# Convolutional channel attention, then patch-matching motif terms, for two images

A Trainium2 kernel in raw Bass, and a series of changes to it. Each change is traced through the code, then its result is given.

`build` runs `attention`, `motif_grams` and `motif_terms` for each of two images, with `prepare` once before the first, and each stage gives every engine its own program inside `nc.Block()`. In `motif_grams` the vector engine normalises `img`, scalar and pool split it into high and low half-precision parts in `split`, and the tensor engine transposes them. Scalar and vector copy the transposes into `turned_hi` and `turned_lo`, from which the tensor engine accumulates Gram blocks that are then used to choose neighbour patches. `motif_terms` gathers the chosen rows into four-slot buffers `near` and `near2` and walks 72 steps of slab and tap, with products on vector, rounding on scalar and sums in PSUM. Inside a block, order across engines comes from counted semaphores such as `lo_done`, `out_hi`, `chunk_done` and `prod_v`.

## The inputs

The reference program's inputs, by name, type and shape:

~~~text
x: float32 [2, 128, 128, 96]
L0_conv_w_qkv: float32 [1, 1, 96, 288]
L0_conv_b_qkv: float32 [288]
L0_conv_w_dw: float32 [3, 3, 1, 288]
L0_conv_b_dw: float32 [288]
L0_conv_temperature: float32 [1, 4, 1, 1]
L0_conv_w_out: float32 [1, 1, 96, 96]
L0_conv_b_out: float32 [96]
~~~

## The kernel

This version passes the check below. Parts that the changes do not touch are left out, as marked.

~~~python
from contextlib import ExitStack
import concourse.bass as bass
from concourse import mybir
ALU = mybir.AluOpType
ACT = mybir.ActivationFunctionType
X = mybir.AxisListType.X
F32 = mybir.dt.float32
F16 = mybir.dt.float16
BF16 = mybir.dt.bfloat16
I32 = mybir.dt.int32
U32 = mybir.dt.uint32
P = 128
B, H, W, C = 2, 128, 128, 96
HEADS = 4
HC = C // HEADS
CV = C + 1
GN = 32
GC = C // GN
TAPS = [(dy, dx) for dy in range(3) for dx in range(3)]
WSCALE = 1024.0
PLANE = W * C
MG = 16
MC = 8
KK = 9
MR = MC * KK
HM, WM = W - 2, C - 2
ROUND = 1.5 * 2.0 ** 23
BIG = 1.0e30
TWO_ONES = 0x3C003C00
PADW = W + 2
XCR = C + 6
QROWS = 32
NQ = H // QROWS
CK = 3 * MC
CW = 5 * CK
SLAB = 16
SLABS = H // SLAB
def first_row(i):
    return max(SLAB * i - 2, 0)
# ... lines 40 to 86 left out
STACKS, STACKS_C = 4, 9
# ... lines 88 to 99 left out
def prepare(nc, k, ins, x, img):
    with ExitStack() as ctx:
        sb = lambda n, s, d: ctx.enter_context(nc.sbuf_tensor(n, s, d))
        sem = lambda n: ctx.enter_context(nc.semaphore(n))
# ... lines 104 to 111 left out
        ps_wv = ctx.enter_context(nc.psum_tensor("ps_wv", [C, 2, 512], F32))
# ... lines 113 to 119 left out
        def _(sp):
            sp.dma_start(w_aug[0:C, :], ins["w_qkv"].rearrange("a b c o -> (a b c) o")).then_inc(weights_in, 16)
            sp.dma_start(w_aug[C:CV, :], ins["b_qkv"].rearrange("(a o) -> a o", a=1)).then_inc(weights_in, 16)
            w_dw = ins["w_dw"].rearrange("a b c o -> c (a b o)")
            sp.dma_start(dw_all[0:C].rearrange("p t o -> p (t o)"), w_dw.to_broadcast([C, KK * 3 * C])
                         ).then_inc(weights_in, 16)
            sp.dma_start(dw_all[C:CV].rearrange("p t o -> p (t o)"), w_dw).then_inc(weights_in, 16)
            sp.dma_start(b_dw[C:CV, :], ins["b_dw"].rearrange("(a o) -> a o", a=1)).then_inc(weights_in, 16)
            sp.dma_start(k["w_out"][:, :], ins["w_out"].rearrange("a b c o -> (a b c) o")).then_inc(weights_in, 16)
            sp.dma_start(k["b_out"][C:CV, :], ins["b_out"].rearrange("(a o) -> a o", a=1)).then_inc(weights_in, 16)
            for h in range(HEADS):
                sp.dma_start(k["temp"][HC * h:HC * h + HC, :],
                             ins["temperature"].rearrange("a h b c -> (a b c) h")[:, h:h + 1]
                             .to_broadcast([HC, 1])).then_inc(weights_in, 16)
            for q in range(NQ):
                sp.dma_start(img[:, QROWS * q:QROWS * (q + 1), :], x[0][:, QROWS * q:QROWS * (q + 1), :]
                             ).then_inc(x_in[q], 16)
            sp.wait_ge(split, 1)
            stack_weights(sp, wqk_hi, wqk_lo, k["wa"], k["wb"], k["wc"], stacked, stacked_c)
            sp.wait_ge(stacked, 16 * STACKS)
            sp.wait_ge(stacked_c, 16 * STACKS_C)
        @block.gpsimd
        def _(pool):
            nc.gpsimd.memset(k["ident"][:, :], 0.0)
            nc.gpsimd.memset(k["same_head"][:, :], 0.0)
            nc.gpsimd.memset(k["order3"][:], 0.0)
            nc.gpsimd.memset(k["same_block"][:, :], 1.0)
            nc.gpsimd.memset(k["group_planes"][:, :], 1.0)
            nc.gpsimd.memset(k["mean_ones"][:, :], 1.0 / P)
            nc.gpsimd.memset(k["zeros"][:, :], 0.0)
            nc.gpsimd.memset(k["eps"][:, :], 1e-5)
            nc.gpsimd.memset(k["plus_round"][:, :], ROUND)
            nc.gpsimd.memset(k["minus_round"][:, :], -ROUND)
            nc.gpsimd.iota(plane_i[:, :], [[0, 1]], base=0, channel_multiplier=1)
            nc.gpsimd.iota(iota_i[:, :], [[1, 32]], base=0, channel_multiplier=0).then_inc(zeroed, 1)
            pool.wait_ge(zeroed, 1)
            nc.gpsimd.affine_select(k["ident"][:, :], k["ident"][:, :], [[-1, P]], ALU.not_equal, 1.0,
                                    base=0, channel_multiplier=1)
            for j in range(3):
                nc.gpsimd.affine_select(k["order3"][:, j, :], k["order3"][:, j, :], [[-1, MC], [-MC, 3], [-3 * MC, 3]],
                                        ALU.not_equal, 1.0, base=-3 * MC * j, channel_multiplier=1)
            nc.gpsimd.affine_select(k["same_head"][:, :], k["same_head"][:, :], [[-HC, HEADS], [0, HC]],
                                    ALU.is_ge, -BIG, base=0, channel_multiplier=1)
            nc.gpsimd.affine_select(k["same_block"][:, :], k["same_block"][:, :], [[-MC, KK], [0, MC]],
                                    ALU.is_ge, 0.0, base=0, channel_multiplier=1)
            nc.gpsimd.affine_select(k["group_planes"][:, :], k["group_planes"][:, :], [[1, P]],
                                    ALU.is_ge, 0.0, base=0, channel_multiplier=-MC).then_inc(zeroed, 1)
            pool.wait_ge(zeroed, 2)
            nc.gpsimd.affine_select(k["group_planes"][:, :], k["group_planes"][:, :], [[-1, P]],
                                    ALU.is_ge, 0.0, base=MC - 1, channel_multiplier=MC)
            nc.gpsimd.affine_select(k["same_head"][:, :], k["same_head"][:, :], [[HC, HEADS], [0, HC]],
                                    ALU.is_ge, -BIG, base=HC - 1, channel_multiplier=-1)
            nc.gpsimd.affine_select(k["same_block"][:, :], k["same_block"][:, :], [[MC, KK], [0, MC]],
                                    ALU.is_ge, 0.0, base=MC - 1, channel_multiplier=-1).then_inc(pooled, 1)
        @block.vector
        def _(dve):
# ... lines 176 to 210 left out
            nc.vector.scalar_tensor_tensor(wqk_lo[:], w_full[:, :, 0:2 * C], WSCALE, wqk_hi[:], ALU.mult,
                                           ALU.subtract).then_inc(split, 1)
            dve.wait_ge(turned, 1)
            nc.vector.tensor_copy(k["wv_t"][:, 0:5, :], ps_wv[:, 0, 0:5 * CV].rearrange("p (t c) -> p t c", c=CV))
# ... lines 215 to 220 left out
        def _(act):
            act.wait_ge(made, 1)
            nc.scalar.activation(wqk_hi[:], w_full[:, :, 0:2 * C], ACT.Copy, scale=WSCALE).then_inc(rounded, 1)
        @block.tensor
        def _(pe):
            pe.wait_ge(pooled, 1)
            pe.wait_ge(made, 1)
            for t in range(KK):
                last = nc.tensor.transpose(ps_wv[:, t // 5, (t % 5) * CV:(t % 5) * CV + CV],
                                           w_full[:, t, 2 * C:3 * C], k["ident"][0:CV, 0:CV])
            last.then_inc(turned, 1)
ATT_SEMS = ("stat_ready", "stat_summed", "stat_rooted", "a_dve", "padded", "ones_made", "ones_in", "turned",
# ... lines 233 to 236 left out
def attention(nc, b, k, x, img, x1_dram, x1_out, sems):
    UNITS = H // 4
    PAIRS = H // 2
    TOP = 12
    MOVES = 6
    with ExitStack() as ctx:
        sb = lambda n, s, d: ctx.enter_context(nc.sbuf_tensor(f"{n}{b}", s, d))
        psum = lambda n, s: ctx.enter_context(nc.psum_tensor(f"{n}{b}", s, F32))
# ... lines 245 to 280 left out
        def _(sp):
            def load_rows(u, s, first=False):
                if b == 0:
                    return
                if not first:
                    sp.wait_ge(turned, u - 1)
                sp.dma_start(img[:, bass.ds(u * 4, 4), :], x[b][:, bass.ds(u * 4, 4), :]
                             ).then_inc(rows_ready[s], 16)
# ... lines 289 to 299 left out
            load_rows(1, 1, True)
            def shift_ones(first, end, sem_):
                for j in range(1, 6):
                    sp.dma_start(flat(xc[C + j:C + j + 1])[:, first:end],
                                 flat(xc[C:C + 1])[:, first + j % 3:end + j % 3]).then_inc(sem_, 16)
            sp.wait_ge(ones_made, 3)
            shift_ones(0, TOP * PADW - 2, ones_in)
# ... lines 307 to 320 left out
            for q in range(NQ):
                sp.wait_ge(evac, (q + 1) * (QROWS // 4))
                rows = slice(QROWS * q, QROWS * q + QROWS)
                sp.dma_start(x1_dram[:, QROWS * C * q:QROWS * C * (q + 1)],
                             img[:, rows, :].rearrange("p a c -> p (a c)")).then_inc(x1_out, 16)
        @block.gpsimd
        def _(pool):
            pool.wait_ge(stat_ready, 2)
            nc.gpsimd.memset(low[:].rearrange("p s y x -> p (s y x)").bitcast(U32), 0).then_inc(ones_made, 1)
            pool.wait_ge(ones_made, 1)
            def ones(first, end, made):
                nc.gpsimd.memset(flat(xc[C:CV])[:, first * PADW:end * PADW].bitcast(U32), TWO_ONES
                                 ).then_inc(ones_made, 1)
                pool.wait_ge(ones_made, made + 1)
                border = xc[C:CV, 0, :] if first == 0 else xc[C:CV, H + 1, :]
                nc.gpsimd.memset(border, 0.0)
                rows = slice(max(first, 1), min(end, H + 1))
                for col in (0, W + 1):
                    last = nc.gpsimd.memset(xc[C:CV, rows, col:col + 1], 0.0)
                last.then_inc(ones_made, 1)
            ones(0, TOP, 1)
            pool.wait_ge(ones_made, 3)
            for t, n in ((xa, P), (xb, P), (xc, C)):
                for row in (0, H + 1):
                    last = nc.gpsimd.memset(t[0:n, row, :], 0.0)
            for col in (0, W + 1):
                last = nc.gpsimd.memset(xa[0:C, 1:H + 1, col:col + 1], 0.0)
            nc.gpsimd.memset(sq_sum[:, :], 0.0).then_inc(padded, 1)
            pool.wait_ge(padded, 1)
            ones(TOP, H + 2, 3)
            def add_squares(u, s, first=False):
                pool.wait_ge(sq_made, u + 1)
                if not first:
                    pool.wait_ge(sq_added, u)
                nc.gpsimd.tensor_tensor(sq_sum[:, :], sq_sum[:, :], squares[:, s, :], ALU.add
                                        ).then_inc(sq_added, 1)
            pool.wait_ge(ones_made, 5)
            add_squares(0, 0, True)
            add_squares(1, 1)
            with pool.Fori(1, PAIRS // 2) as i:
                for s in range(2):
                    add_squares(i * 2 + s, s)
        @block.vector
        def _(dve):
# ... lines 365 to 371 left out
            dve.wait_ge(ones_made, 1)
            def norm(u, s, first=False):
                dve.wait_ge(turned, u + 1)
                if not first:
                    dve.wait_ge(hi_done, u - 1)
                    dve.wait_ge(lo_done, u - 1)
                nc.vector.tensor_scalar(z[:, s, :], ps_w[0:C, s, :], mom_t[:, 0:1], mom_t[:, 1:2], ALU.subtract,
                                        ALU.mult).then_inc(normed, 1)
            def low_part(u, s, first=False):
                dve.wait_ge(hi_done, u + 1)
                if not first:
# ... lines 383 to 401 left out
            for u in range(PAIRS - 4, PAIRS):
                qk_low(u, u % 2)
            dve.wait_ge(gram_out, 1)
            g = lambda j: gram[:, j * C:j * C + C]
            c.then_wait(nc.vector.tensor_tensor(sc[:, :], g(0), g(1), ALU.add))
            c.then_wait(nc.vector.tensor_tensor(sc[:, :], sc[:, :], g(2), ALU.add))
            dve.wait_ge(att_act, 1)
            c.then_wait(nc.vector.tensor_scalar(small[:, 2:4], small[:, 2:4], 1e-12 * WSCALE, None, ALU.max))
            c.then_wait(nc.vector.reciprocal(small[:, 4:6], small[:, 2:4]))
            nc.vector.tensor_scalar(sc[:, :], sc[:, :], small[:, 4:5], None, ALU.mult)
# ... lines 412 to 416 left out
            c.then_wait(nc.vector.tensor_reduce(small[:, 7:8], sc[:, :], X, ALU.max))
            c.then_wait(nc.vector.tensor_scalar(small[:, 8:9], small[:, 7:8], -1.0, None, ALU.mult))
            dve.sem_inc(att, 1)
            dve.wait_ge(att_act, 2)
            c.then_wait(nc.vector.reciprocal(small[:, 10:11], small[:, 9:10]))
            c.then_wait(nc.vector.tensor_scalar(probs[:, :], probs[:, :], small[:, 10:11], None, ALU.mult))
            dve.sem_inc(att, 1)
            dve.wait_ge(att_act, 4)
# ... lines 425 to 434 left out
            PER = QROWS // 4
# ... lines 436 to 490 left out
        def _(pe):
            def turn(u, s, first=False):
                if b > 0:
                    pe.wait_ge(rows_ready[s], (u - s) * 8 + 16)
                if not first:
                    pe.wait_ge(normed, u - 1)
                for r in range(4):
                    last = nc.tensor.transpose(ps_w[0:C, s, r * W:r * W + W], img[:, 4 * u + r, :], k["ident"][:, :])
                last.then_inc(turned, 1)
            def conv(bank, y, rows, wa, wb, wc, n, sem_):
# ... lines 501 to 509 left out
                last.then_inc(sem_, 1)
            def conv_qk(u, s, first=False):
                if not first:
                    pe.wait_ge(qk_lo, u - 1)
# ... lines 514 to 581 left out
            last.then_inc(att_pe, 1)
            def conv_out(u, s, first=False):
                if not first:
                    pe.wait_ge(evac, u - 1)
                conv(ps[s], u * 4, 4, wfa, wfb, wfc, C, outs)
# ... lines 587 to 600 left out
                             skip_group_check=True).then_inc(outs, 1)
            conv_out(1, 1, True)
            for u in range(2, UNITS):
                conv_out(u, u % 2)
GRAM_SEMS = ("m_ready", "m_summed", "m_rooted", "m_dve", "m_cleared", "m_normed", "m_hi", "m_lo", "turned_h", "turned_l",
             "out_h", "out_l", "chunk_done", "f_out", "grams_out", "post_pe", "post_act", "picks", "picks_spread",
             "pick_pe", "grams_out2", "next_in", "next_stats")
def motif_grams(nc, b, k, img, x_after, f_dram, x1_out, att_sems, sems):
    CHUNK = 24
    COLS = CHUNK + 2
    PIECE = 12
    PIECES = C // PIECE
    UNITS = C // 2
    PER_PIECE = PIECE // 2
    PER_CHUNK = CHUNK // 2
    BLOCKS = 31
    XP = W + 2
    TCOLS = MG * COLS * CK
    LAG = 2
    with ExitStack() as ctx:
        sb = lambda n, s, d: ctx.enter_context(nc.sbuf_tensor(f"{n}{b}", s, d))
        split = [sb(f"split{s}_", [P, 2, XP, PIECE], F16) for s in range(2)]
        turned_hi = [sb(f"turned_hi{s}_", [P, TCOLS + 8], F16) for s in range(2)]
        turned_lo = [sb(f"turned_lo{s}_", [P, TCOLS + 8], F16) for s in range(2)]
        x_next = sb("x_next", [P, QROWS, C], F32) if x_after is not None else None
        part = sb("m_part", [P, 4, GN], F32)
        mom = sb("m_mom", [P, 2, GN], F32)
        g_half = sb("g_half", [CW, MG, CW], F32)
        g_turn = sb("g_turn", [MR, MG, MR], F32)
        g_all = sb("g_all", [MR, MG, MR], F32)
        blk = sb("blk", [MR, MG, MC], F32)
# ... lines 632 to 637 left out
        block_picks = sb("block_picks", [MG, 3, KK], F32)
        both = sb("both", [P, 2, 3, KK], F32)
        bank = [ctx.enter_context(nc.psum_tensor(f"ps_m{j}_{b}", [P, 512], F32)) for j in range(8)]
        acc, ps_hi, ps_lo = bank[0:4], bank[4:6], bank[6:8]
        ps_s, ps_t, ps_a = bank[7], bank[4:7], bank[0:2]
        (ready, summed, rooted, own, cleared, normed, hi_done, lo_done, turn_hi, turn_lo, out_hi, out_lo, chunk_done,
         f_out, gram_out, post_pe, post_act, picks, picks_spread, pick_pe, gram_out2, next_in,
         next_stats) = (sems[n] for n in GRAM_SEMS)
        PER = 6
        sums = lambda: ps_s[:, 0:2 * GN].rearrange("p (a g) -> p a g", g=GN)
        piece = lambda j: img[:, :, PIECE * j:PIECE * j + PIECE]
        half = lambda j, h: split[j % 2][:, h, 0:W, :]
        six = lambda t: t[:].bitcast(F16)[0:HM, 0:6 * P].rearrange("p (j g c) -> p j g c", g=MG, c=MC)
        def columns(t, col):
            v = t[0:HM, 0:TCOLS].rearrange("p (g j c) -> p j g c", g=MG, c=MC)
            return v[:, 3 * col:3 * col + 6]
        def places(u):
            q = min(u // PER_CHUNK, C // CHUNK - 1)
            at = [(q, 2 * u - CHUNK * q)]
            return ([(q - 1, CHUNK)] if u == PER_CHUNK * q and q > 0 else []) + at
        block = ctx.enter_context(nc.Block())
        @block.sync
        def _(sp):
            if b + 1 < B:
                for s_ in att_sems.values():
                    sp.sem_clear(s_)
            def load_next(q):
                if x_after is not None:
                    if q > 0:
                        sp.wait_ge(next_stats, q)
                    sp.dma_start(x_next[:], x_after[:, QROWS * q:QROWS * q + QROWS, :]).then_inc(next_in, 16)
            for q in range(NQ):
                load_next(q)
            sp.wait_ge(normed, PIECES)
            for q in range(NQ):
                rows = slice(QROWS * q, QROWS * q + QROWS)
                sp.dma_start(f_dram[:, QROWS * C * q:QROWS * C * (q + 1)],
                             img[:, rows, :].rearrange("p a c -> p (a c)")).then_inc(f_out, 16)
            sp.wait_ge(f_out, 16 * NQ)
        @block.gpsimd
        def _(pool):
            for s in range(2):
                nc.gpsimd.memset(split[s][:, :, W:XP, :].rearrange("p h x c -> p h (x c)"), 0.0).then_inc(cleared, 1)
                nc.gpsimd.memset(turned_hi[s][0:HM, TCOLS:TCOLS + MC], 0.0).then_inc(cleared, 1)
            for j in range(PIECES):
                pool.wait_ge(hi_done, j + 1)
                nc.gpsimd.tensor_tensor(half(j, 1), piece(j), half(j, 0), ALU.subtract).then_inc(lo_done, 1)
        @block.scalar
        def _(act):
            group_stats_root(nc, act, k, sums(), mom, summed, rooted)
            def high(j):
                act.wait_ge(normed, j + 1)
                if j >= 2:
                    act.wait_ge(turn_lo, PER_PIECE * (j - 1))
                nc.scalar.activation(half(j, 0), piece(j), ACT.Copy).then_inc(hi_done, 1)
            def out(u):
                act.wait_ge(turn_hi, u + 1)
                for q, col in places(u):
                    if q >= 2:
                        act.wait_ge(chunk_done, q - 1)
                    last = nc.scalar.activation(columns(turned_hi[q % 2], col), six(ps_hi[u % 2]), ACT.Copy)
                last.then_inc(out_hi, 1)
            high(0)
            high(1)
            for u in range(UNITS):
                out(u)
                if u % PER_PIECE == PER_PIECE - 1 and u // PER_PIECE + 2 < PIECES:
                    high(u // PER_PIECE + 2)
            for j in (0, 2):
                act.wait_ge(chunk_done, C // CHUNK + j // 2)
                nc.scalar.activation(g_half[:, 4 * j:4 * j + 4, :], acc[j][0:CW, 0:4 * CW]
                                     .rearrange("p (g r) -> p g r", r=CW), ACT.Copy
                                     ).then_inc(gram_out2 if j == 2 else gram_out, 1)
            for j in range(3):
                n = min(PER, MG - PER * j)
                act.wait_ge(post_pe, j + 1)
                nc.scalar.activation(g_turn[:, PER * j:PER * j + n, :],
                                     ps_t[j][0:MR, 0:n * MR].rearrange("p (g r) -> p g r", r=MR),
                                     ACT.Copy).then_inc(post_act, 1)
        @block.tensor
        def _(pe):
            group_stats_sums(nc, pe, k, part, sums(), ready, summed)
            for j in range(4):
                nc.tensor.matmul(acc[j][:, 0:4 * CW], k["zeros"][:, 0:P], k["zeros"][:, 0:4 * CW], start=True,
                                 stop=False, skip_group_check=True)
            def turn(u):
                if u == 0:
                    pe.wait_ge(cleared, 4)
                if u % PER_PIECE == 0:
                    pe.wait_ge(hi_done, u // PER_PIECE + 1)
                    pe.wait_ge(lo_done, u // PER_PIECE + 1)
                for h, ps, out_, done in ((0, ps_hi, out_hi, turn_hi), (1, ps_lo, out_lo, turn_lo)):
                    if u >= 2:
                        pe.wait_ge(out_, u - 1)
                    for j in range(6):
                        c_, ki = 2 * u + j // 3, j % 3
                        last = nc.tensor.transpose(ps[u % 2][:].bitcast(F16)[:, P * j:P * j + P],
                                                   split[(u // PER_PIECE) % 2][:, h, ki:ki + W, c_ % PIECE],
                                                   k["ident16"][:, :])
                    last.then_inc(done, 1)
# ... lines 738 to 740 left out
            def gram(m, groups=range(MG)):
# ... lines 742 to 744 left out
                pe.wait_ge(out_hi, first_need(m) + 1)
                pe.wait_ge(out_lo, first_need(m) + 1)
                for g in groups:
                    a = (g * COLS + at) * CK
                    for t in (turned_hi[s], turned_lo[s]):
                        last = nc.tensor.matmul(acc[g // 4][:, CW * (g % 4):CW * (g % 4) + CW],
                                                turned_hi[s][0:HM, a:a + P], t[0:HM, a:a + CW], start=False, stop=False,
                                                skip_group_check=True)
                if m % 8 == 7 or m == BLOCKS - 1:
                    last.then_inc(chunk_done, 1)
                return m
            def last_column():
                pe.wait_ge(out_hi, UNITS)
                pe.wait_ge(out_lo, UNITS)
                for j in range(3):
                    nc.tensor.matmul(ps_t[j][0:MR, 0:PER * MR], k["zeros"][:, 0:MR], k["zeros"][:, 0:PER * MR],
                                     start=True, stop=False, skip_group_check=True)
                for g in range(MG):
                    a = (g * COLS + WM - 1 - (C - CHUNK)) * CK
                    out = ps_t[g // PER][0:MR, (g % PER) * MR:(g % PER) * MR + MR]
                    for t in (turned_hi[1], turned_lo[1]):
                        nc.tensor.matmul(out.rearrange("r (p i j) -> r p i j", i=3, j=3), t[0:HM, a:a + MR],
                                         turned_hi[1][0:HM, a:a + MR].rearrange("x (j i p) -> x p i j", i=3, j=3),
                                         start=False, stop=False, skip_group_check=True)
            m = 0
            for u in range(UNITS):
                turn(u)
                while m < BLOCKS and first_need(m) <= u - LAG:
                    gram(m)
# ... lines 774 to 778 left out
            for g in range(MG):
                if g in (0, 8):
                    pe.wait_ge(gram_out if g == 0 else gram_out2, 2)
                for j in range(3):
                    last = nc.tensor.matmul(ps_t[g // PER][0:MR, (g % PER) * MR:(g % PER) * MR + MR],
                                            g_half[:, g, CK * j:CK * j + MR], k["order3"][:, j, :],
                                            start=False, stop=(j == 2), skip_group_check=True)
                if g % PER == PER - 1 or g == MG - 1:
                    last.then_inc(post_pe, 1)
            order = k["order3"][0:MR, 0, :]
            for g in range(MG):
                if g % PER == 0:
                    pe.wait_ge(post_act, g // PER + 1)
                out = ps_t[g // PER][0:MR, (g % PER) * MR:(g % PER) * MR + MR]
                nc.tensor.matmul(out, g_turn[:, g, :], order, start=True, stop=False)
                last = nc.tensor.matmul(out, order, g_turn[:, g, :], start=False, stop=True)
                if g % PER == PER - 1 or g == MG - 1:
                    last.then_inc(post_pe, 1)
            nc.tensor.matmul(ps_a[0][0:MR, 0:MG * MC], k["ident"][0:MR, 0:MR],
                             k["own_big"][:].rearrange("p g d -> p (g d)"), start=True, stop=False)
            pe.wait_ge(pick_pe, 1)
            nc.tensor.matmul(ps_a[0][0:MR, 0:MG * MC], k["same_block"][:, :],
                             tmp[:].rearrange("p g d -> p (g d)"), start=False, stop=True).then_inc(post_pe, 1)
            pe.wait_ge(pick_pe, 2)
            nc.tensor.transpose(ps_a[1][0:MG, 0:MR], mn[:, :], k["ident"][0:MR, 0:MR]).then_inc(post_pe, 1)
            pe.wait_ge(picks, 1)
            nc.tensor.matmul(ps_s[:, 0:3 * KK], k["group_planes"][:, :],
                             block_picks[:].rearrange("g v j -> g (v j)"), start=True, stop=True
                             ).then_inc(picks_spread, 1)
        @block.vector
        def _(dve):
            c = Count(dve, own)
            group_stats(nc, dve, c, k["stats"], k["dev"], part, sums(), mom, ready, summed, rooted)
            def norm(j):
                for g in range(PIECE // GC * j, PIECE // GC * (j + 1)):
                    fg = img[:, :, GC * g:GC * g + GC]
                    last = nc.vector.tensor_scalar(fg, fg, mom[:, 0, g:g + 1], mom[:, 1, g:g + 1], ALU.subtract,
                                                   ALU.mult)
                last.then_inc(normed, 1)
            def out(u):
                dve.wait_ge(turn_lo, u + 1)
                for q, col in places(u):
                    if q >= 2:
                        dve.wait_ge(chunk_done, q - 1)
                    last = nc.vector.tensor_scalar(columns(turned_lo[q % 2], col), six(ps_lo[u % 2]), 2.0, None,
                                                   ALU.mult)
                last.then_inc(out_lo, 1)
            def next_share(u):
                q, first = u // PER_CHUNK, GN * (u % PER_CHUNK) // PER_CHUNK
                if x_after is not None:
                    if u % PER_CHUNK == 0:
                        dve.wait_ge(next_in, 16 * (q + 1))
                    last = chunk_stats(nc, x_next, 0, k["stats"], q, range(first, GN * (u % PER_CHUNK + 1) // PER_CHUNK))
                    if u % PER_CHUNK == PER_CHUNK - 1:
                        last.then_inc(next_stats, 1)
            dve.wait_ge(x1_out, 16 * NQ)
            norm(0)
            norm(1)
            for u in range(UNITS):
                if u % PER_PIECE == 0 and u // PER_PIECE + 2 < PIECES:
                    norm(u // PER_PIECE + 2)
                out(u)
                next_share(u)
            for j in (1, 3):
                dve.wait_ge(chunk_done, C // CHUNK + j // 2)
                nc.vector.tensor_copy(g_half[:, 4 * j:4 * j + 4, :], acc[j][0:CW, 0:4 * CW]
                                      .rearrange("p (g r) -> p g r", r=CW)).then_inc(gram_out2 if j == 3 else gram_out, 1)
            for j in range(3):
                n = min(PER, MG - PER * j)
                third = slice(PER * j, PER * j + n)
                dve.wait_ge(post_pe, 3 + j + 1)
                c.then_wait(nc.vector.tensor_tensor(
                    g_all[:, third, :], ps_t[j][0:MR, 0:n * MR].rearrange("p (g r) -> p g r", r=MR),
# ... lines 852 to 858 left out
            dve.sem_inc(pick_pe, 1)
            dve.wait_ge(post_pe, 7)
            c.then_wait(nc.vector.scalar_tensor_tensor(
                d2[:], blk[:], -2.0, ps_a[0][0:MR, 0:MG * MC].rearrange("p (g d) -> p g d", d=MC), ALU.mult, ALU.add))
# ... lines 863 to 867 left out
            dve.sem_inc(pick_pe, 1)
            dve.wait_ge(post_pe, 8)
            c.then_wait(nc.vector.tensor_copy(nnt[:, :], ps_a[1][0:MG, 0:MR]))
            u, ge, ku, kui, t1, t2 = (sel[:, j, :] for j in range(6))
# ... lines 872 to 879 left out
            c.then_wait(nc.vector.tensor_tensor(t1, u, jj_less, ALU.subtract))
            c.then_wait(nc.vector.tensor_scalar(ge, t1, 0.0, None, ALU.is_ge))
            c.then_wait(nc.vector.tensor_scalar(t1, t1, float(KK), None, ALU.add))
            c.then_wait(nc.vector.scalar_tensor_tensor(ku, ge, -float(KK), t1, ALU.mult, ALU.add))
            c.then_wait(nc.vector.scalar_tensor_tensor(cu, ge, -1.0, jj, ALU.add, ALU.add))
            c.then_wait(nc.vector.tensor_scalar(t1, ku, 3.0, None, ALU.is_ge))
            c.then_wait(nc.vector.tensor_scalar(t2, ku, 6.0, None, ALU.is_ge))
            c.then_wait(nc.vector.tensor_tensor(kui, t1, t2, ALU.add))
            c.then_wait(nc.vector.scalar_tensor_tensor(in_plane, kui, float(C - 3), ku, ALU.mult, ALU.add))
            dve.sem_inc(picks, 1)
            dve.wait_ge(picks_spread, 1)
            c.then_wait(nc.vector.tensor_tensor(
                both[:], ps_s[:, 0:3 * KK].rearrange("p (v j) -> p v j", j=KK)
# ... lines 893 to 895 left out
def motif_terms(nc, b, k, x, f_dram, x1_dram, out, gram_sems):
    R = SLAB
    N = SLABS
    SLOTS = 4
    NR = R + 2
    BR = 4
    PRODS, RNDS = 4, 3
    with ExitStack() as ctx:
        sb = lambda n, s, d: ctx.enter_context(nc.sbuf_tensor(f"{n}{b}", s, d))
        sem = lambda n: ctx.enter_context(nc.semaphore(f"{n}{b}"))
        near = sb("near", [P, SLOTS, NR * C], F32)
        near2 = sb("near2", [P, SLOTS, NR * C], F32)
        fc = sb("fc", [P, SLOTS, R * C], F32)
        x1c = sb("x1c", [P, SLOTS, R * C], F32)
        prod = sb("prod", [P, PRODS, R, WM], F32)
        rnd_m = sb("rnd_m", [P, 2, R, WM], F32)
        rnd = sb("rnd", [P, RNDS, R, WM], F32)
        over = sb("over", [P, 2, R, WM], BF16)
        offset = sb("offset", [P, 2], F32)
        scale = sb("scale", [P, KK], F32)
        index = sb("index", [P, 2, N], I32)
        acc = [ctx.enter_context(nc.psum_tensor(f"acc{s}_{b}", [P, R // BR, 512], F32)) for s in range(2)]
        (own, scaled, indexed, edged, prod_v, prod_p, rm_done, rnd_done, over_done, acc_done, out_ready,
         fold) = (
            sem(n) for n in ("t_dve", "scaled", "indexed", "edged", "prod_v", "prod_p", "rm_done",
                             "rnd_done", "over_done", "acc_done", "out_ready", "fold"))
        stored, near_in, near2_in, fc_in, x1_in = ([sem(f"{n}{j}_") for j in range(SLOTS)]
                                                   for n in ("stored", "near_in", "near2_in", "fc_in", "x1_in"))
        moved = [sem(f"moved{s}_") for s in range(2)]
        steps = [(2 * m + s, sh) for m in range(N // 2) for sh in range(KK) for s in range(2)]
        number = {st: n for n, st in enumerate(steps)}
        on_pool = [False for i, sh in steps]
        after = {i: number[(i, KK - 1)] + 1 for i in range(N)}
        last_row = lambda i: min(R * i + R - 1, HM - 1)
        def product_made(eng, n):
            eng.wait_ge(prod_p if on_pool[n] else prod_v, sum(p == on_pool[n] for p in on_pool[:n + 1]))
        def product_inputs(eng, n):
            i, sh = steps[n]
            s = i % SLOTS
            if sh == 0:
                eng.wait_ge(near_in[s], 16 * (i // SLOTS + 1))
                eng.wait_ge(fc_in[s], 16 * (i // SLOTS + 1))
                eng.wait_ge(edged, 2 if i == N - 1 else 1)
            else:
                eng.wait_ge(moved[i % 2], 16 * (8 * (i // 2) + sh))
            if n >= PRODS:
                eng.wait_ge(over_done, n - PRODS + 1)
# ... lines 943 to 951 left out
        out_p = out[b].rearrange("y x c -> y (x c)")
        block = ctx.enter_context(nc.Block())
        @block.sync
        def _(sp):
            def load_rows(dst, src, i, sem_):
                sp.dma_start(dst[:, i % SLOTS, :], src[:, R * i * C:(R * i + R) * C]).then_inc(sem_[i % SLOTS], 16)
            def store(i):
                sp.wait_ge(out_ready, i + 1)
                sp.dma_start(out_p[:, R * i * C:(R * i + R) * C], x1c[:, i % SLOTS, :]
                             ).then_inc(stored[i % SLOTS], 16)
            if b + 1 < B:
                for s_ in gram_sems.values():
                    sp.sem_clear(s_)
            for i in range(2):
                load_rows(fc, f_dram, i, fc_in)
            for n, (i, sh) in enumerate(steps):
# ... lines 968 to 976 left out
                        product_made(sp, number[(i - 2, KK - 2)])
                        if b == 1:
                            sp.wait_ge(fold, i - 1)
                    load_rows(fc, f_dram, i + 2, fc_in)
                if i >= 2 and sh == 2:
                    store(i - 2)
                if sh == 2 and i < 2:
                    load_rows(x1c, x1_dram, i, x1_in)
                if sh == 4 and i + 2 < N:
                    if i >= 2:
                        sp.wait_ge(stored[(i + 2) % SLOTS], 16 * ((i + 2) // SLOTS))
                    load_rows(x1c, x1_dram, i + 2, x1_in)
            for i in range(N - 2, N):
                store(i)
            for j in range(SLOTS):
                sp.wait_ge(stored[j], 16 * (N // SLOTS))
        @block.gpsimd
        def _(pool):
            def gather(i, second):
                s = i % SLOTS
                pool.indirect_dma_start(
                    (near2 if second else near)[:, s, run(i)], None, f_dram.rearrange("y (e o) -> (y e) o", o=1),
                    bass.IndirectOffsetOnAxis(ap=index[:, second, i:i + 1], axis=0)
                ).then_inc((near2_in if second else near_in)[s], 16)
            nc.gpsimd.memset(near[:, 0, 0:2 * C], 0.0).then_inc(edged, 1)
            pool.wait_ge(indexed, 1)
            for second in range(2):
                gather(0, second)
                gather(1, second)
            for n, (i, sh) in enumerate(steps):
                if sh in (1, 3) and i + 2 < N:
                    product_made(pool, n)
                    if sh == 1 and i + 2 == N - 1:
                        nc.gpsimd.memset(near[:, (i + 2) % SLOTS, R * C:NR * C], 0.0).then_inc(edged, 1)
                    gather(i + 2, sh // 2)
                if on_pool[n]:
                    product_inputs(pool, n)
                    product(nc.gpsimd, n).then_inc(prod_p, 1)
        @block.vector
        def _(dve):
# ... lines 1017 to 1020 left out
            nc.vector.tensor_tensor(index[:], offset[:, :].unsqueeze(2).to_broadcast([P, 2, N]),
                                    k["row_base"][:, :].unsqueeze(1).to_broadcast([P, 2, N]), ALU.add
                                    ).then_inc(indexed, 1)
            c.then_wait(nc.vector.tensor_scalar(scale[:, :], k["second_block"][:, :], pick[:, 1, 2:3], None,
                                                ALU.mult))
            nc.vector.scalar_tensor_tensor(scale[:, :], k["first_part"][:, :], pick[:, 0, 2:3], scale[:, :],
# ... lines 1027 to 1035 left out
            def finish(i):
                dve.wait_ge(acc_done, after[i])
                dve.wait_ge(x1_in[i % SLOTS], 16 * (i // SLOTS + 1))
                if b == 1:
                    dve.wait_ge(fold, i + 1)
                v = x1c[:, i % SLOTS, :].rearrange("p (m c) -> p m c", c=BR * C)
                nc.vector.tensor_tensor(v, v, acc[i % 2][:, :, 0:BR * C], ALU.add).then_inc(out_ready, 1)
# ... lines 1043 to 1052 left out
                for r, in_rows in rows:
                    for cols, in_cols in ((slice(2, C - 2), 3.0), (slice(0, C, C - 1), 1.0),
                                          (slice(1, C - 1, C - 3), 2.0)):
                        last = nc.vector.scalar_tensor_tensor(xv[:, r, cols], fv[:, r, cols], in_rows * in_cols,
                                                              xv[:, r, cols], ALU.mult, ALU.add)
                last.then_inc(fold, 1)
            LAG = 2
            for n in range(len(steps) + LAG):
                if n < len(steps) and not on_pool[n]:
                    product_inputs(dve, n)
                    product(nc.vector, n).then_inc(prod_v, 1)
                if n >= LAG:
                    overshoot(n - LAG)
                    i, sh = steps[n - LAG]
                    if i >= 2 and sh == 0:
                        finish(i - 2)
                    if b == 1 and sh == 3:
                        own_patches(i)
            finish(N - 2)
            finish(N - 1)
        @block.scalar
        def _(act):
            act.wait_ge(scaled, 1)
            for n, (i, sh) in enumerate(steps):
                product_made(act, n)
                if n >= 2:
                    act.wait_ge(rnd_done, n - 1)
                nc.scalar.activation(rnd_m[:, n % 2], prod[:, n % PRODS], ACT.Identity,
                                     bias=k["plus_round"][:, 0:1], scale=scale[:, sh:sh + 1]).then_inc(rm_done, 1)
                act.wait_ge(rm_done, n + 1)
                if n >= RNDS:
                    act.wait_ge(acc_done, n - RNDS + 1)
                nc.scalar.activation(rnd[:, n % RNDS], rnd_m[:, n % 2], ACT.Identity,
                                     bias=k["minus_round"][:, 0:1]).then_inc(rnd_done, 1)
        @block.tensor
        def _(pe):
            for n, (i, sh) in enumerate(steps):
                dx = TAPS[sh][1]
                bank = acc[i % 2]
                if sh == 0:
                    if i >= 2:
                        pe.wait_ge(out_ready, i - 1)
                    for m in range(R // BR):
                        nc.tensor.matmul(bank[:, m, 0:BR * C], k["zeros"][:, 0:P], k["zeros"][:, 0:BR * C],
                                         start=True, stop=False, skip_group_check=True)
                o = lambda m: bank[:, m, 0:BR * C].rearrange("p (r c) -> p r c", c=C)[:, :, dx:dx + WM]
                pe.wait_ge(rnd_done, n + 1)
                for m in range(R // BR):
                    nc.tensor.matmul(o(m), k["ident"][:, :], rnd[:, n % RNDS, BR * m:BR * m + BR, :], start=False,
                                     stop=False, skip_group_check=True)
                pe.wait_ge(over_done, n + 1)
                for m in range(R // BR):
                    last = nc.tensor.matmul(o(m), k["minus_ident"][:, :], over[:, n % 2, BR * m:BR * m + BR, :],
                                            start=False, stop=(sh == KK - 1), skip_group_check=True)
                last.then_inc(acc_done, 1)
def build(nc, x, w_qkv, b_qkv, w_dw, b_dw, temperature, w_out, b_out, out):
    f_dram = [nc.dram_tensor(f"f_planes{b}", (H, PLANE), F32).ap() for b in range(B)]
    x1_dram = [nc.dram_tensor(f"x1_planes{b}", (H, PLANE), F32).ap() for b in range(B)]
    ins = dict(w_qkv=w_qkv, b_qkv=b_qkv, w_dw=w_dw, b_dw=b_dw, temperature=temperature, w_out=w_out, b_out=b_out)
    with ExitStack() as ctx:
        sb = lambda n, s, d: ctx.enter_context(nc.sbuf_tensor(n, s, d))
# ... lines 1114 to 1129 left out
        x1_out = [ctx.enter_context(nc.semaphore(f"x1_out{b}")) for b in range(B)]
        gram_sems = {n: ctx.enter_context(nc.semaphore(n)) for n in GRAM_SEMS}
        att_sems = {n: ctx.enter_context(nc.semaphore(n)) for n in ATT_SEMS}
        for b in range(B):
            with nc.sbuf_tensor(f"img{b}", [P, H, C], F32) as img:
                if b == 0:
                    prepare(nc, k, ins, x, img)
                attention(nc, b, k, x, img, x1_dram[b], x1_out[b], att_sems)
                motif_grams(nc, b, k, img, x[b + 1] if b + 1 < B else None, f_dram[b], x1_out[b], att_sems, gram_sems)
            motif_terms(nc, b, k, x, f_dram[b], x1_dram[b], out, gram_sems)
_INS = ["x", "L0_conv_w_qkv", "L0_conv_b_qkv", "L0_conv_w_dw", "L0_conv_b_dw", "L0_conv_temperature",
        "L0_conv_w_out", "L0_conv_b_out"]
def kernel(**inputs):
    import numpy as np
    import concourse.bacc as bacc
# ... lines 1145 to 1148 left out
    for name in _INS:
        a = np.ascontiguousarray(inputs[name])
        arrays[f"in_{name}"] = a
        args.append(nc.dram_tensor(f"in_{name}", a.shape, my.dt.from_np(a.dtype), kind="ExternalInput").ap())
    out = nc.dram_tensor("out_0", (B, H, W, C), F32, kind="ExternalOutput").ap()
# ... lines 1154 to 1157 left out
~~~

## The check

Each version is built for the chip and then run in the instruction-level simulator with its race detector on. The run must end, and the outputs must be finite and agree with the reference within bounds. A version can fail by a data race (a PSUM bank conflict among them), a semaphore race, a deadlock, NaN or inf, wrong values, a read of memory that it has not written, or a refusal by the build. The simulator fills memory that was never written with NaN and refuses most reads of bytes that still belong to an earlier tile.

## Change 1, to the kernel above

This one passes the check and is taken as given; a later change starts from it.

~~~diff
--- before.py
+++ after.py
@@ -925,6 +925,7 @@
         steps = [(2 * m + s, sh) for m in range(N // 2) for sh in range(KK) for s in range(2)]
         number = {st: n for n, st in enumerate(steps)}
         on_pool = [False for i, sh in steps]
+        STATS_PER, STATS_AT, LOAD_AT = 13, 19, 7
         after = {i: number[(i, KK - 1)] + 1 for i in range(N)}
         last_row = lambda i: min(R * i + R - 1, HM - 1)
         def product_made(eng, n):
@@ -955,6 +956,13 @@
         def _(sp):
             def load_rows(dst, src, i, sem_):
                 sp.dma_start(dst[:, i % SLOTS, :], src[:, R * i * C:(R * i + R) * C]).then_inc(sem_[i % SLOTS], 16)
+            def load_next(q, piece):
+                cols, slot = QROWS // 4, QROWS * (q % 2)
+                if q >= 2 and piece == 0:
+                    sp.wait_ge(next_stats, q - 1)
+                sp.dma_start(x_next[:, slot + cols * piece:slot + cols * (piece + 1), :],
+                             x[b + 1][:, QROWS * q + cols * piece:QROWS * q + cols * (piece + 1), :]
+                             ).then_inc(next_in[q % 2], 16)
             def store(i):
                 sp.wait_ge(out_ready, i + 1)
                 sp.dma_start(out_p[:, R * i * C:(R * i + R) * C], x1c[:, i % SLOTS, :]
~~~

## Change 2, on top of change 1

This one passes the check and is taken as given; later changes start from it.

~~~diff
--- before.py
+++ after.py
@@ -604,8 +604,8 @@
                 conv_out(u, u % 2)
 GRAM_SEMS = ("m_ready", "m_summed", "m_rooted", "m_dve", "m_cleared", "m_normed", "m_hi", "m_lo", "turned_h", "turned_l",
              "out_h", "out_l", "chunk_done", "f_out", "grams_out", "post_pe", "post_act", "picks", "picks_spread",
-             "pick_pe", "grams_out2", "next_in", "next_stats")
-def motif_grams(nc, b, k, img, x_after, f_dram, x1_out, att_sems, sems):
+             "pick_pe", "grams_out2")
+def motif_grams(nc, b, k, img, f_dram, x1_out, att_sems, sems):
     CHUNK = 24
     COLS = CHUNK + 2
     PIECE = 12
@@ -622,7 +622,6 @@
         split = [sb(f"split{s}_", [P, 2, XP, PIECE], F16) for s in range(2)]
         turned_hi = [sb(f"turned_hi{s}_", [P, TCOLS + 8], F16) for s in range(2)]
         turned_lo = [sb(f"turned_lo{s}_", [P, TCOLS + 8], F16) for s in range(2)]
-        x_next = sb("x_next", [P, QROWS, C], F32) if x_after is not None else None
         part = sb("m_part", [P, 4, GN], F32)
         mom = sb("m_mom", [P, 2, GN], F32)
         g_half = sb("g_half", [CW, MG, CW], F32)
@@ -641,8 +640,7 @@
         acc, ps_hi, ps_lo = bank[0:4], bank[4:6], bank[6:8]
         ps_s, ps_t, ps_a = bank[7], bank[4:7], bank[0:2]
         (ready, summed, rooted, own, cleared, normed, hi_done, lo_done, turn_hi, turn_lo, out_hi, out_lo, chunk_done,
-         f_out, gram_out, post_pe, post_act, picks, picks_spread, pick_pe, gram_out2, next_in,
-         next_stats) = (sems[n] for n in GRAM_SEMS)
+         f_out, gram_out, post_pe, post_act, picks, picks_spread, pick_pe, gram_out2) = (sems[n] for n in GRAM_SEMS)
         PER = 6
         sums = lambda: ps_s[:, 0:2 * GN].rearrange("p (a g) -> p a g", g=GN)
         piece = lambda j: img[:, :, PIECE * j:PIECE * j + PIECE]
@@ -661,13 +659,6 @@
             if b + 1 < B:
                 for s_ in att_sems.values():
                     sp.sem_clear(s_)
-            def load_next(q):
-                if x_after is not None:
-                    if q > 0:
-                        sp.wait_ge(next_stats, q)
-                    sp.dma_start(x_next[:], x_after[:, QROWS * q:QROWS * q + QROWS, :]).then_inc(next_in, 16)
-            for q in range(NQ):
-                load_next(q)
             sp.wait_ge(normed, PIECES)
             for q in range(NQ):
                 rows = slice(QROWS * q, QROWS * q + QROWS)
@@ -823,14 +814,6 @@
                     last = nc.vector.tensor_scalar(columns(turned_lo[q % 2], col), six(ps_lo[u % 2]), 2.0, None,
                                                    ALU.mult)
                 last.then_inc(out_lo, 1)
-            def next_share(u):
-                q, first = u // PER_CHUNK, GN * (u % PER_CHUNK) // PER_CHUNK
-                if x_after is not None:
-                    if u % PER_CHUNK == 0:
-                        dve.wait_ge(next_in, 16 * (q + 1))
-                    last = chunk_stats(nc, x_next, 0, k["stats"], q, range(first, GN * (u % PER_CHUNK + 1) // PER_CHUNK))
-                    if u % PER_CHUNK == PER_CHUNK - 1:
-                        last.then_inc(next_stats, 1)
             dve.wait_ge(x1_out, 16 * NQ)
             norm(0)
             norm(1)
@@ -838,7 +821,6 @@
                 if u % PER_PIECE == 0 and u // PER_PIECE + 2 < PIECES:
                     norm(u // PER_PIECE + 2)
                 out(u)
-                next_share(u)
             for j in (1, 3):
                 dve.wait_ge(chunk_done, C // CHUNK + j // 2)
                 nc.vector.tensor_copy(g_half[:, 4 * j:4 * j + 4, :], acc[j][0:CW, 0:4 * CW]
@@ -911,6 +893,10 @@
         rnd_m = sb("rnd_m", [P, 2, R, WM], F32)
         rnd = sb("rnd", [P, RNDS, R, WM], F32)
         over = sb("over", [P, 2, R, WM], BF16)
+        if b + 1 < B:
+            x_next = sb("x_next", [P, 2 * QROWS, C], F32)
+            next_in = [sem(f"next_in{j}_") for j in range(2)]
+            next_stats = sem("next_stats")
         offset = sb("offset", [P, 2], F32)
         scale = sb("scale", [P, KK], F32)
         index = sb("index", [P, 2, N], I32)
@@ -990,6 +976,9 @@
                     store(i - 2)
                 if sh == 2 and i < 2:
                     load_rows(x1c, x1_dram, i, x1_in)
+                q, part = (n - LOAD_AT) // STATS_PER, (n - LOAD_AT) % STATS_PER
+                if b + 1 < B and 0 <= q < NQ and part in (0, 3, 6, 9):
+                    load_next(q, part // 3)
                 if sh == 4 and i + 2 < N:
                     if i >= 2:
                         sp.wait_ge(stored[(i + 2) % SLOTS], 16 * ((i + 2) // SLOTS))
@@ -1064,6 +1053,15 @@
                         last = nc.vector.scalar_tensor_tensor(xv[:, r, cols], fv[:, r, cols], in_rows * in_cols,
                                                               xv[:, r, cols], ALU.mult, ALU.add)
                 last.then_inc(fold, 1)
+            def stats_share(n):
+                q, part = (n - STATS_AT) // STATS_PER, (n - STATS_AT) % STATS_PER
+                if 0 <= q < NQ:
+                    if part == 0:
+                        dve.wait_ge(next_in[q % 2], 64 * (q // 2 + 1))
+                    groups = range(GN * part // STATS_PER, GN * (part + 1) // STATS_PER)
+                    last = chunk_stats(nc, x_next, QROWS * (q % 2), k["stats"], q, groups)
+                    if part == STATS_PER - 1:
+                        last.then_inc(next_stats, 1)
             LAG = 2
             for n in range(len(steps) + LAG):
                 if n < len(steps) and not on_pool[n]:
@@ -1076,8 +1074,12 @@
                         finish(i - 2)
                     if b == 1 and sh == 3:
                         own_patches(i)
+                if b + 1 < B and n < len(steps):
+                    stats_share(n)
             finish(N - 2)
             finish(N - 1)
+            if b + 1 < B:
+                dve.wait_ge(next_stats, NQ)
         @block.scalar
         def _(act):
             act.wait_ge(scaled, 1)
@@ -1143,7 +1145,7 @@
                 if b == 0:
                     prepare(nc, k, ins, x, img)
                 attention(nc, b, k, x, img, x1_dram[b], x1_out[b], att_sems)
-                motif_grams(nc, b, k, img, x[b + 1] if b + 1 < B else None, f_dram[b], x1_out[b], att_sems, gram_sems)
+                motif_grams(nc, b, k, img, f_dram[b], x1_out[b], att_sems, gram_sems)
             motif_terms(nc, b, k, x, f_dram[b], x1_dram[b], out, gram_sems)
 _INS = ["x", "L0_conv_w_qkv", "L0_conv_b_qkv", "L0_conv_w_dw", "L0_conv_b_dw", "L0_conv_temperature",
         "L0_conv_w_out", "L0_conv_b_out"]
~~~

## Change 3, on top of change 2

~~~diff
--- before.py
+++ after.py
@@ -325,7 +325,6 @@
                              img[:, rows, :].rearrange("p a c -> p (a c)")).then_inc(x1_out, 16)
         @block.gpsimd
         def _(pool):
-            pool.wait_ge(stat_ready, 2)
             nc.gpsimd.memset(low[:].rearrange("p s y x -> p (s y x)").bitcast(U32), 0).then_inc(ones_made, 1)
             pool.wait_ge(ones_made, 1)
             def ones(first, end, made):
@@ -668,8 +667,9 @@
         @block.gpsimd
         def _(pool):
             for s in range(2):
-                nc.gpsimd.memset(split[s][:, :, W:XP, :].rearrange("p h x c -> p h (x c)"), 0.0).then_inc(cleared, 1)
-                nc.gpsimd.memset(turned_hi[s][0:HM, TCOLS:TCOLS + MC], 0.0).then_inc(cleared, 1)
+                nc.gpsimd.memset(split[s][:, :, W:XP, :].rearrange("p h x c -> p h (x c)"), 0.0)
+                nc.gpsimd.memset(turned_hi[s][:].bitcast(U32), 0)
+                nc.gpsimd.memset(turned_lo[s][:].bitcast(U32), 0).then_inc(cleared, 1)
             for j in range(PIECES):
                 pool.wait_ge(hi_done, j + 1)
                 nc.gpsimd.tensor_tensor(half(j, 1), piece(j), half(j, 0), ALU.subtract).then_inc(lo_done, 1)
@@ -684,7 +684,9 @@
             def out(u):
                 act.wait_ge(turn_hi, u + 1)
                 for q, col in places(u):
-                    if q >= 2:
+                    if q < 2:
+                        act.wait_ge(cleared, q + 1)
+                    else:
                         act.wait_ge(chunk_done, q - 1)
                     last = nc.scalar.activation(columns(turned_hi[q % 2], col), six(ps_hi[u % 2]), ACT.Copy)
                 last.then_inc(out_hi, 1)
@@ -712,8 +714,6 @@
                 nc.tensor.matmul(acc[j][:, 0:4 * CW], k["zeros"][:, 0:P], k["zeros"][:, 0:4 * CW], start=True,
                                  stop=False, skip_group_check=True)
             def turn(u):
-                if u == 0:
-                    pe.wait_ge(cleared, 4)
                 if u % PER_PIECE == 0:
                     pe.wait_ge(hi_done, u // PER_PIECE + 1)
                     pe.wait_ge(lo_done, u // PER_PIECE + 1)
@@ -739,7 +739,7 @@
                     a = (g * COLS + at) * CK
                     for t in (turned_hi[s], turned_lo[s]):
                         last = nc.tensor.matmul(acc[g // 4][:, CW * (g % 4):CW * (g % 4) + CW],
-                                                turned_hi[s][0:HM, a:a + P], t[0:HM, a:a + CW], start=False, stop=False,
+                                                turned_hi[s][:, a:a + P], t[:, a:a + CW], start=False, stop=False,
                                                 skip_group_check=True)
                 if m % 8 == 7 or m == BLOCKS - 1:
                     last.then_inc(chunk_done, 1)
@@ -754,8 +754,8 @@
                     a = (g * COLS + WM - 1 - (C - CHUNK)) * CK
                     out = ps_t[g // PER][0:MR, (g % PER) * MR:(g % PER) * MR + MR]
                     for t in (turned_hi[1], turned_lo[1]):
-                        nc.tensor.matmul(out.rearrange("r (p i j) -> r p i j", i=3, j=3), t[0:HM, a:a + MR],
-                                         turned_hi[1][0:HM, a:a + MR].rearrange("x (j i p) -> x p i j", i=3, j=3),
+                        nc.tensor.matmul(out.rearrange("r (p i j) -> r p i j", i=3, j=3), t[:, a:a + MR],
+                                         turned_hi[1][:, a:a + MR].rearrange("x (j i p) -> x p i j", i=3, j=3),
                                          start=False, stop=False, skip_group_check=True)
             m = 0
             for u in range(UNITS):
@@ -809,7 +809,9 @@
             def out(u):
                 dve.wait_ge(turn_lo, u + 1)
                 for q, col in places(u):
-                    if q >= 2:
+                    if q < 2:
+                        dve.wait_ge(cleared, q + 1)
+                    else:
                         dve.wait_ge(chunk_done, q - 1)
                     last = nc.vector.tensor_scalar(columns(turned_lo[q % 2], col), six(ps_lo[u % 2]), 2.0, None,
                                                    ALU.mult)
@@ -824,7 +826,7 @@
             for j in (1, 3):
                 dve.wait_ge(chunk_done, C // CHUNK + j // 2)
                 nc.vector.tensor_copy(g_half[:, 4 * j:4 * j + 4, :], acc[j][0:CW, 0:4 * CW]
-                                      .rearrange("p (g r) -> p g r", r=CW)).then_inc(gram_out2 if j == 3 else gram_out, 1)
+                                      .rearrange("p (g r) -> p g r", r=CW)).then_inc(gram_out, 1)
             for j in range(3):
                 n = min(PER, MG - PER * j)
                 third = slice(PER * j, PER * j + n)
@@ -974,7 +976,7 @@
                     load_rows(fc, f_dram, i + 2, fc_in)
                 if i >= 2 and sh == 2:
                     store(i - 2)
-                if sh == 2 and i < 2:
+                if sh == 1 and i < 2:
                     load_rows(x1c, x1_dram, i, x1_in)
                 q, part = (n - LOAD_AT) // STATS_PER, (n - LOAD_AT) % STATS_PER
                 if b + 1 < B and 0 <= q < NQ and part in (0, 3, 6, 9):
@@ -1002,7 +1004,9 @@
                 gather(1, second)
             for n, (i, sh) in enumerate(steps):
                 if sh in (1, 3) and i + 2 < N:
-                    product_made(pool, n)
+                    if sh == 1 and i >= 2:
+                        product_made(pool, number[(i - 2, KK - 1)])
+                        product_made(pool, number[(i - 2, KK - 2)])
                     if sh == 1 and i + 2 == N - 1:
                         nc.gpsimd.memset(near[:, (i + 2) % SLOTS, R * C:NR * C], 0.0).then_inc(edged, 1)
                     gather(i + 2, sh // 2)
~~~

The change clears `turned_hi` and `turned_lo` whole, contracts over all partitions, moves the `cleared` waits, and alters the `gram_out` increments and the waits before gathers. Two things are to be checked: whether `gram_out` and `gram_out2` each reach the counts the tensor engine waits for, and whether rows `HM` to `P` of `turned_hi` and `turned_lo` are zero before `gram` and `last_column` read them.

The four copies into `g_half` are shared: scalar runs `for j in (0, 2):` and vector runs `for j in (1, 3):`. Scalar raises `gram_out` for j = 0 and `gram_out2` for j = 2. Vector now ends both copies with `.then_inc(gram_out, 1)`. So `gram_out` collects three increments and `gram_out2` one, while the tensor engine still executes `pe.wait_ge(gram_out if g == 0 else gram_out2, 2)`.

At g = 0 the count 2 has to mean scalar's groups 0 to 3 and vector's groups 4 to 7. Vector's j = 3 copy waits only for `chunk_done` at 4 + 1 = 5, and the loop over `g` raises only `post_pe`, so nothing holds that third increment until the wait has passed. Vector's two increments alone can satisfy it while scalar's copy is unfinished. This is a semaphore race. A second fault, `gram_out2` stopping at 1 where g = 8 needs 2, lies later in the same tensor stream.

The `turned` memsets cover all 128 partitions, both `out` functions wait for `cleared` and write only `t[0:HM, ...]`, so rows 126 and 127 stay zero.

Verdict: it fails with a semaphore race.

Result: the version failed with a semaphore race.

~~~text
SemaphoreRace: DVE (I-9803) increments semaphore 116:grams_out from 2 to 3 and is not ordered after PE (I-9493)'s wait for it >= 2, which can be met by Activation (I-7694) (incremented it to 2) and also by this update: on hardware the wait may pass after either.
~~~

## Change 4, on top of change 2

~~~diff
--- before.py
+++ after.py
@@ -325,7 +325,6 @@
                              img[:, rows, :].rearrange("p a c -> p (a c)")).then_inc(x1_out, 16)
         @block.gpsimd
         def _(pool):
-            pool.wait_ge(stat_ready, 2)
             nc.gpsimd.memset(low[:].rearrange("p s y x -> p (s y x)").bitcast(U32), 0).then_inc(ones_made, 1)
             pool.wait_ge(ones_made, 1)
             def ones(first, end, made):
@@ -668,8 +667,9 @@
         @block.gpsimd
         def _(pool):
             for s in range(2):
-                nc.gpsimd.memset(split[s][:, :, W:XP, :].rearrange("p h x c -> p h (x c)"), 0.0).then_inc(cleared, 1)
-                nc.gpsimd.memset(turned_hi[s][0:HM, TCOLS:TCOLS + MC], 0.0).then_inc(cleared, 1)
+                nc.gpsimd.memset(split[s][:, :, W:XP, :].rearrange("p h x c -> p h (x c)"), 0.0)
+                nc.gpsimd.memset(turned_hi[s][:].bitcast(U32), 0)
+                nc.gpsimd.memset(turned_lo[s][:].bitcast(U32), 0).then_inc(cleared, 1)
             for j in range(PIECES):
                 pool.wait_ge(hi_done, j + 1)
                 nc.gpsimd.tensor_tensor(half(j, 1), piece(j), half(j, 0), ALU.subtract).then_inc(lo_done, 1)
@@ -684,7 +684,9 @@
             def out(u):
                 act.wait_ge(turn_hi, u + 1)
                 for q, col in places(u):
-                    if q >= 2:
+                    if q < 2:
+                        act.wait_ge(cleared, q + 1)
+                    else:
                         act.wait_ge(chunk_done, q - 1)
                     last = nc.scalar.activation(columns(turned_hi[q % 2], col), six(ps_hi[u % 2]), ACT.Copy)
                 last.then_inc(out_hi, 1)
@@ -712,8 +714,6 @@
                 nc.tensor.matmul(acc[j][:, 0:4 * CW], k["zeros"][:, 0:P], k["zeros"][:, 0:4 * CW], start=True,
                                  stop=False, skip_group_check=True)
             def turn(u):
-                if u == 0:
-                    pe.wait_ge(cleared, 4)
                 if u % PER_PIECE == 0:
                     pe.wait_ge(hi_done, u // PER_PIECE + 1)
                     pe.wait_ge(lo_done, u // PER_PIECE + 1)
@@ -739,7 +739,7 @@
                     a = (g * COLS + at) * CK
                     for t in (turned_hi[s], turned_lo[s]):
                         last = nc.tensor.matmul(acc[g // 4][:, CW * (g % 4):CW * (g % 4) + CW],
-                                                turned_hi[s][0:HM, a:a + P], t[0:HM, a:a + CW], start=False, stop=False,
+                                                turned_hi[s][:, a:a + P], t[:, a:a + CW], start=False, stop=False,
                                                 skip_group_check=True)
                 if m % 8 == 7 or m == BLOCKS - 1:
                     last.then_inc(chunk_done, 1)
@@ -974,7 +974,7 @@
                     load_rows(fc, f_dram, i + 2, fc_in)
                 if i >= 2 and sh == 2:
                     store(i - 2)
-                if sh == 2 and i < 2:
+                if sh == 1 and i < 2:
                     load_rows(x1c, x1_dram, i, x1_in)
                 q, part = (n - LOAD_AT) // STATS_PER, (n - LOAD_AT) % STATS_PER
                 if b + 1 < B and 0 <= q < NQ and part in (0, 3, 6, 9):
@@ -1002,7 +1002,9 @@
                 gather(1, second)
             for n, (i, sh) in enumerate(steps):
                 if sh in (1, 3) and i + 2 < N:
-                    product_made(pool, n)
+                    if sh == 1 and i >= 2:
+                        product_made(pool, number[(i - 2, KK - 1)])
+                        product_made(pool, number[(i - 2, KK - 2)])
                     if sh == 1 and i + 2 == N - 1:
                         nc.gpsimd.memset(near[:, (i + 2) % SLOTS, R * C:NR * C], 0.0).then_inc(edged, 1)
                     gather(i + 2, sh // 2)
~~~

The change clears `turned_hi` and `turned_lo` whole, lets `gram` contract over all partitions, moves the `cleared` wait from `turn` to the scalar engine's `out`, and alters the gather waits. Two things are to be checked: whether the vector engine's `out` writes `turned_lo` only after the pool's memset of it, and whether each `gather` starts after the last read of its `near` or `near2` slot.

Vector's `out` waits `dve.wait_ge(turn_lo, u + 1)` and, for `q` below 2, nothing else. `turn_lo` is raised by transposes that follow `pe.wait_ge(lo_done, u // PER_PIECE + 1)`, which is at least 1. The first `lo_done` comes from the pool's `tensor_tensor`, queued behind all six memsets. The Trainium skill's "GPSIMD Engine Reference" says each core serves the same 16 partitions of every instruction, begins the next only after its share of the last, and completion needs all eight cores. So `lo_done` at 1 means both `turned_lo` memsets have landed before vector writes. Scalar's `out` has its own wait for `cleared`, and both `out` functions write only `t[0:HM, ...]`, so `gram` finds zeros in rows 126 and 127.

`gather(i + 2, sh // 2)` refills slot `(i + 2) % SLOTS`. For `i` below 2 these are slots 2 and 3, never used before. Otherwise the previous holder is slab `i - 2`, and the pool waits for its step `KK - 1`: at i = 2 that is n = 16, so `prod_v` at 17. This ninth product itself waited for all eight `moved` transfers of its slab. The `sh == 3` gather stands behind the same wait.

Verdict: it passes the check.

Result: the version passed the check.

## Change 5, on top of change 2

~~~diff
--- before.py
+++ after.py
@@ -325,7 +325,6 @@
                              img[:, rows, :].rearrange("p a c -> p (a c)")).then_inc(x1_out, 16)
         @block.gpsimd
         def _(pool):
-            pool.wait_ge(stat_ready, 2)
             nc.gpsimd.memset(low[:].rearrange("p s y x -> p (s y x)").bitcast(U32), 0).then_inc(ones_made, 1)
             pool.wait_ge(ones_made, 1)
             def ones(first, end, made):
@@ -668,8 +667,9 @@
         @block.gpsimd
         def _(pool):
             for s in range(2):
-                nc.gpsimd.memset(split[s][:, :, W:XP, :].rearrange("p h x c -> p h (x c)"), 0.0).then_inc(cleared, 1)
-                nc.gpsimd.memset(turned_hi[s][0:HM, TCOLS:TCOLS + MC], 0.0).then_inc(cleared, 1)
+                nc.gpsimd.memset(split[s][:, :, W:XP, :].rearrange("p h x c -> p h (x c)"), 0.0)
+                nc.gpsimd.memset(turned_hi[s][:].bitcast(U32), 0)
+                nc.gpsimd.memset(turned_lo[s][:].bitcast(U32), 0).then_inc(cleared, 1)
             for j in range(PIECES):
                 pool.wait_ge(hi_done, j + 1)
                 nc.gpsimd.tensor_tensor(half(j, 1), piece(j), half(j, 0), ALU.subtract).then_inc(lo_done, 1)
@@ -684,7 +684,9 @@
             def out(u):
                 act.wait_ge(turn_hi, u + 1)
                 for q, col in places(u):
-                    if q >= 2:
+                    if q < 2:
+                        act.wait_ge(cleared, q + 1)
+                    else:
                         act.wait_ge(chunk_done, q - 1)
                     last = nc.scalar.activation(columns(turned_hi[q % 2], col), six(ps_hi[u % 2]), ACT.Copy)
                 last.then_inc(out_hi, 1)
@@ -712,8 +714,6 @@
                 nc.tensor.matmul(acc[j][:, 0:4 * CW], k["zeros"][:, 0:P], k["zeros"][:, 0:4 * CW], start=True,
                                  stop=False, skip_group_check=True)
             def turn(u):
-                if u == 0:
-                    pe.wait_ge(cleared, 4)
                 if u % PER_PIECE == 0:
                     pe.wait_ge(hi_done, u // PER_PIECE + 1)
                     pe.wait_ge(lo_done, u // PER_PIECE + 1)
@@ -739,7 +739,7 @@
                     a = (g * COLS + at) * CK
                     for t in (turned_hi[s], turned_lo[s]):
                         last = nc.tensor.matmul(acc[g // 4][:, CW * (g % 4):CW * (g % 4) + CW],
-                                                turned_hi[s][0:HM, a:a + P], t[0:HM, a:a + CW], start=False, stop=False,
+                                                turned_hi[s][:, a:a + P], t[:, a:a + CW], start=False, stop=False,
                                                 skip_group_check=True)
                 if m % 8 == 7 or m == BLOCKS - 1:
                     last.then_inc(chunk_done, 1)
@@ -754,8 +754,8 @@
                     a = (g * COLS + WM - 1 - (C - CHUNK)) * CK
                     out = ps_t[g // PER][0:MR, (g % PER) * MR:(g % PER) * MR + MR]
                     for t in (turned_hi[1], turned_lo[1]):
-                        nc.tensor.matmul(out.rearrange("r (p i j) -> r p i j", i=3, j=3), t[0:HM, a:a + MR],
-                                         turned_hi[1][0:HM, a:a + MR].rearrange("x (j i p) -> x p i j", i=3, j=3),
+                        nc.tensor.matmul(out.rearrange("r (p i j) -> r p i j", i=3, j=3), t[:, a:a + MR],
+                                         turned_hi[1][:, a:a + MR].rearrange("x (j i p) -> x p i j", i=3, j=3),
                                          start=False, stop=False, skip_group_check=True)
             m = 0
             for u in range(UNITS):
@@ -809,7 +809,9 @@
             def out(u):
                 dve.wait_ge(turn_lo, u + 1)
                 for q, col in places(u):
-                    if q >= 2:
+                    if q < 2:
+                        dve.wait_ge(cleared, q + 1)
+                    else:
                         dve.wait_ge(chunk_done, q - 1)
                     last = nc.vector.tensor_scalar(columns(turned_lo[q % 2], col), six(ps_lo[u % 2]), 2.0, None,
                                                    ALU.mult)
@@ -974,7 +976,7 @@
                     load_rows(fc, f_dram, i + 2, fc_in)
                 if i >= 2 and sh == 2:
                     store(i - 2)
-                if sh == 2 and i < 2:
+                if sh == 1 and i < 2:
                     load_rows(x1c, x1_dram, i, x1_in)
                 q, part = (n - LOAD_AT) // STATS_PER, (n - LOAD_AT) % STATS_PER
                 if b + 1 < B and 0 <= q < NQ and part in (0, 3, 6, 9):
@@ -1002,7 +1004,9 @@
                 gather(1, second)
             for n, (i, sh) in enumerate(steps):
                 if sh in (1, 3) and i + 2 < N:
-                    product_made(pool, n)
+                    if sh == 1 and i >= 2:
+                        product_made(pool, number[(i - 2, KK - 1)])
+                        product_made(pool, number[(i - 2, KK - 2)])
                     if sh == 1 and i + 2 == N - 1:
                         nc.gpsimd.memset(near[:, (i + 2) % SLOTS, R * C:NR * C], 0.0).then_inc(edged, 1)
                     gather(i + 2, sh // 2)
~~~

The change clears `turned_hi` and `turned_lo` whole, makes `gram` and `last_column` contract over all partitions, moves the `cleared` waits from `turn` to both `out` functions, and alters the gather waits. Two things are to be checked: whether `turn` reads the tail of `split` only after its memset, and whether each `gather` starts after the last read of its `near` or `near2` slot.

`turn` reads `split[(u // PER_PIECE) % 2][:, h, ki:ki + W, c_ % PIECE]` with `ki` up to 2, so it reaches columns 128 and 129, the tail `W:XP`. Only the pool memset writes that tail, because `half` stops at `W`. Before reading, `turn(0)` waits for `lo_done` at 1, raised by the pool's first `tensor_tensor`, which follows the memsets of both slots. By the Trainium skill's "GPSIMD Engine Reference", each core finishes its share of one instruction before the next, and completion covers all eight cores. That one count therefore proves both tails cleared. The two `cleared` increments also meet the new waits of `q + 1`, 1 and 2, and `columns` gives both `out` functions only rows `0:HM`, so rows 126 and 127 are zero for `gram` and `last_column`.

Slot `(i + 2) % SLOTS` of `near` or `near2` last held slab `i - 2`. For `i` of 0 or 1 there is no such slab. At i = 5 the pool waits for step (3, 8), n = 35, meaning `prod_v` at 36. That product's own `product_inputs` required `moved[1]` at 16 * (8 + 8) = 256, all sixteen moves through slab 3. The slot-3 memset and both gathers come after this wait.

Verdict: it passes the check.

Result: the version passed the check.
